# A change to a kernel

A Trainium2 kernel in raw Bass. Each change is traced through the code before it is run; then its result is given, and at the end why.

## The inputs

From the reference program:

~~~python
kernel_name = 'mk_seq_postln_d1_jaxref_r4_9dc92a'
_drawn_inputs = setup_inputs
def setup_inputs(seed: int=0):
    np.random.seed(seed)
    _w = jnp.asarray
    def _L0_attn_setup():
        import jax, jax.numpy as jnp
        import numpy as np
        D_MODEL = 256
        D_STATE = 64
        EXPAND = 2
        D_INNER = D_MODEL * EXPAND
        DT_RANK = 32
        B, L = (4, 1024)
        key = jax.random.key(seed)
        ks = jax.random.split(key, 8)
        s = lambda fan_in: 1.0 / np.sqrt(fan_in)
        return {'x': jax.random.normal(ks[0], (B, L, D_MODEL), dtype=jnp.float32), 'W_in': jax.random.uniform(ks[1], (2 * D_INNER, D_MODEL), minval=-s(D_MODEL), maxval=s(D_MODEL)), 'conv_w': jax.random.uniform(ks[2], (D_INNER, 1, 4), minval=-s(4), maxval=s(4)), 'conv_b': jax.random.uniform(ks[3], (D_INNER,), minval=-s(4), maxval=s(4)), 'W_x': jax.random.uniform(ks[4], (DT_RANK + 2 * D_STATE, D_INNER), minval=-s(D_INNER), maxval=s(D_INNER)), 'W_dt': jax.random.uniform(ks[5], (D_INNER, DT_RANK), minval=-s(DT_RANK), maxval=s(DT_RANK)), 'b_dt': jax.random.uniform(ks[6], (D_INNER,), minval=-s(DT_RANK), maxval=s(DT_RANK)), 'W_out': jax.random.uniform(ks[7], (D_MODEL, D_INNER), minval=-s(D_INNER), maxval=s(D_INNER))}
    _L0_attn_in = _L0_attn_setup()
    def _L0_ffn_setup():
        import jax, jax.numpy as jnp
        import numpy as np
        E = 16
        K = 4
        NG = 4
        TG = 2
        SCALE = 2.5
        NORM_TOPK = True
        H = 256
        I = 128
        SH_I = I * 2
        B, S = (2, 512)
        key = jax.random.key(seed)
        ks = jax.random.split(key, 9)
        def w(k, shape, fan_in):
            return jax.random.normal(k, shape, jnp.float32) * (1.0 / np.sqrt(fan_in))
        return {'hidden_states': jax.random.normal(ks[0], (B, S, H), jnp.float32), 'gate_w': w(ks[1], (E, H), H), 'gate_bias': jnp.zeros((E,), jnp.float32), 'Wg': w(ks[2], (E, I, H), H), 'Wu': w(ks[3], (E, I, H), H), 'Wd': w(ks[4], (E, H, I), I), 'Ws_g': w(ks[5], (SH_I, H), H), 'Ws_u': w(ks[6], (SH_I, H), H), 'Ws_d': w(ks[7], (H, SH_I), SH_I)}
    _L0_ffn_in = _L0_ffn_setup()
    _d = {'L0_attn_x': _L0_attn_in['x'], 'L0_attn_W_in': _L0_attn_in['W_in'], 'L0_attn_conv_w': _L0_attn_in['conv_w'], 'L0_attn_conv_b': _L0_attn_in['conv_b'], 'L0_attn_W_x': _L0_attn_in['W_x'], 'L0_attn_W_dt': _L0_attn_in['W_dt'], 'L0_attn_b_dt': _L0_attn_in['b_dt'], 'L0_attn_W_out': _L0_attn_in['W_out'], 'L0_ffn_gate_w': _L0_ffn_in['gate_w'], 'L0_ffn_gate_bias': _L0_ffn_in['gate_bias'], 'L0_ffn_Wg': _L0_ffn_in['Wg'], 'L0_ffn_Wu': _L0_ffn_in['Wu'], 'L0_ffn_Wd': _L0_ffn_in['Wd'], 'L0_ffn_Ws_g': _L0_ffn_in['Ws_g'], 'L0_ffn_Ws_u': _L0_ffn_in['Ws_u'], 'L0_ffn_Ws_d': _L0_ffn_in['Ws_d']}
    _x0 = _d['L0_attn_x']
    _d['L0_attn_x'] = jax.random.normal(jax.random.fold_in(jax.random.key(seed), 1), (2, 2048, 256), dtype=_x0.dtype)
    del _x0
    return _d
def setup_inputs(seed=0):
    import zlib
    import numpy as np
    out = dict(_drawn_inputs(seed))
    spreads = {'L0_ffn_gate_bias': (0.0, 0.1)}
    factors = {'L0_attn_W_x': 6.592, 'L0_attn_W_dt': 6.322, 'L0_attn_b_dt': 5.03}
    for name, (base, spread) in spreads.items():
        noise = np.random.default_rng([zlib.crc32(name.encode()), seed]).standard_normal(out[name].shape)
        drawn = base * np.exp(spread * noise) if base else spread * noise
        out[name] = jnp.asarray(drawn.astype(out[name].dtype))
    for name, factor in factors.items():
        out[name] = (out[name] * factor).astype(out[name].dtype)
    return out
~~~

## The kernel

This version passes the check below. Parts that the changes do not touch are left out, as marked.

~~~python
import concourse.bass as bass
from concourse import mybir
from contextlib import ExitStack
P = 128
F32 = mybir.dt.float32
F32R = mybir.dt.float32r
BF16 = mybir.dt.bfloat16
I32 = mybir.dt.int32
ALU = mybir.AluOpType
ACT = mybir.ActivationFunctionType
AX_X = mybir.AxisListType.X
EPS = 1e-5
SCALE = 2.5
TOP = 4
# ... lines 15 to 18 left out
def mamba_moe(nc, x_tok, x_T, w_in_T, conv_w, conv_b, w_x_T, w_dt_T, b_dt, w_out_T,
              gate_w_T, gate_bias, wg_T, wu_T, wd_T, ws_g_T, ws_u_T, ws_d_T, out, seq_len):
    N, D = x_tok.shape
# ... lines 22 to 24 left out
    E, _, I = wg_T.shape
# ... lines 26 to 28 left out
    SUB = T // P
# ... lines 30 to 34 left out
    HT = NT // HALVES
# ... lines 36 to 39 left out
    NTILES = -(-(N * TOP + E * (P - 1)) // P // (SUB * RING)) * SUB * RING
# ... lines 41 to 50 left out
    with ExitStack() as ctx:
# ... lines 52 to 55 left out
        psum = ctx.enter_context(nc.psum_tensor("psum", [P, 8, T], F32))
# ... lines 57 to 121 left out
        before = p1sb("before", [P, NG, NG])
# ... lines 123 to 164 left out
        y_in = [p2sb(f"y_in{i}", [P, TOP, D]) for i in range(SUB)]
        y_out += y_in[0:2]
# ... lines 167 to 171 left out
        y_in += [sb(f"y_in{SUB + i}", [P, TOP, D], F32, p3) for i in range(LATE_IN)]
        sb("between", [P, E * D + RING * SUB * ROW], F32, p3)
        y_in += [sb(f"y_in{SUB + i}", [P, TOP, D], F32, p3) for i in range(LATE_IN, 2 * LATE_IN)]
# ... lines 175 to 178 left out
        names = """w_in_x_in w_in_z_in w_x_in w_dt_in w_out_in gate_in w_sgu_in w_sd_in consts_in bias_in
# ... lines 180 to 182 left out
            xc_done m_done
            wx_mm dt_hi dt_lo dt_ones wdt_mm abs_done exp_done ln_done sp_done y_done
            wout_mm ln_in bn bn_mv norm_step norm_ready x1_done xt_mm x1T_h x1T_l
            logit_mm logit_out gate_mm gate_sum gate_exp route_step sel_done rank_mm routed sent0 sent1 sent2
            sgu_mm ssilu h_done sd_mm res_done
            raw_in0 raw_in1 table_step table_mm table_done pad_at_done pad_ready pads_out w_high w_low w_stored gu_hi_in d_hi_in
            tile_in0 tile_in1 tile_in2 tile_in3 t_mm t_h t_l gu_mm g_silu e_mul at_mm a_h a_l y_mm
            y_evac y_id_done y_sent0_0 y_sent1_0 y_sent2_0 y_sent3_0 y_sent0_1 y_sent1_1 y_sent4_1 y_sent5_1
            y_in0 y_in1 y_in2 y_in3 y_in4 y_in5 y_in6 y_in7 y_in8 y_in9 y_in10 y_in11 y_in12 y_in13 y_in14 y_in15
            y_in16 y_in17 y_in18 y_in19 y_paired y_total
            y_used0 y_used1 y_used2 y_used3 y_paired_dve y_summed last_step cut_done
            o_bn o_agg o_norm o_ready o_done o_done_dve stored""".split()
        s = {n: sem(n) for n in names}
        def at_least_alone(eng, name, n):
            if isinstance(n, int):
                return at_least(eng, name, n)
            n = eng.to_reg(n)
            eng.wait_ge(s["ones_ready"], 1)
            eng.wait_ge(s[name], n)
        def at_least(eng, name, n):
            if isinstance(n, int) and n <= 0:
                return
            eng.wait_ge(s[name], n)
        TABLE_STEPS = (10, 35)
        def table_bank(h, i):
            at = (3 * SUB + 1) * E + i * LISTED[h]
            return psum[0:1, (2, 4)[h], at:at + LISTED[h]]
        NORM_STEPS = 11
        NQ = NTILES // SUB
        def quad(j, u):
            return RING * j + u, u % RING, j + u // RING, u % 2
        def table_values(eng, table, q, most):
            return nc.values_load_multi_w_load_instructions(
                table[0:1, bass.ds(SUB * q, SUB)], engines=(eng.engine,), min_val=0, max_val=most,
                skip_runtime_bounds_check_because="the table is clamped to these bounds")[1]
        def quads_done(tokens):
            return min(-(-(-(-(tokens * TOP + E * (P - 1)) // P)) // SUB), NQ)
        def is_first(j, u):
            return isinstance(j, int) and j == 0 and u == 0
        EQS, BQ = EARLY // SUB, MOST_DONE // SUB
        HQ, HB = FIRST_DONE // SUB, FIRST_DONE // SUB // RING
        NB = NTILES // SUB // RING
        HG = HT
        assert NB - HG >= HB and EARLY < FIRST_DONE
        def half_of(j, u):
            return int((j if isinstance(j, int) else j.min_val) * RING + u >= HQ)
        def each_quad(iteration):
            for q in range(NQ):
                iteration(0, q)
        LAG = 5
        def block_beside(q):
            n = q - HQ - LAG
            return [(b // SUB, b % SUB) for b in range(BESIDE) if b * (NQ - HQ - LAG) // BESIDE == n]
        BESIDE = SUB * HG
        LATE_BLOCKS = range(SUB * HG, SUB * 2 * HG)
        MOST_BLOCKS, LAST_BLOCKS = LATE_BLOCKS[:SUB * (HG - 1)], LATE_BLOCKS[SUB * (HG - 1):]
# ... lines 239 to 249 stand in the diff
                return RING + u - (NQ - 2)
            return u % RING if half_of(j, u) == 0 else u % 2
        def y_left(eng, j, u):
            q, slot, turn, par = quad(j, u)
            if isinstance(q, int) and q < 0:
                return
            if half_of(j, u) == 0:
                at_least(eng, f"y_sent{slot}_0", 16 * SUB * (turn + 1))
            else:
                at_least(eng, f"y_sent{par}_1", 16 * SUB * (RING // 2 * (turn - HB) + slot // 2 + 1))
        def out_free(eng, j, u):
            if u >= NQ - 2:
                return
            y_left(eng, j, u - (RING if half_of(j, u) == 0 or half_of(j, u - 2) == 0 else 2))
        def results_sent(eng, h, end):
            for b in range((RING, 2)[h]):
                at_least(eng, f"y_sent{b}_{h}", 16 * SUB * (end // RING if h == 0 else (min(end, NQ - 2) - HQ) // 2))
            for q in range(NQ - 2, end):
                at_least(eng, f"y_sent{out_slot(0, q)}_{h}", 16 * SUB)
        def late_slot(b):
            return SUB + b - SUB * HG
        def sum_of(g, i):
            return psum[:, 2 * (g - HG) + i // 2, (i % 2) * D:(i % 2 + 1) * D]
        GU_COLS, D_COLS = KD * 2 * I, D
        GU_PIECES, PIECES = E * GU_COLS // WCOLS, (E * GU_COLS + E * D_COLS) // WCOLS
        def piece(i, gu, d):
            if i < GU_PIECES:
                n = WCOLS // GU_COLS
                return gu[:, i * n:(i + 1) * n, :, :].rearrange("p e k i -> p (e k i)")
            n, i = WCOLS // D_COLS, i - GU_PIECES
            return d[:, i * n:(i + 1) * n, :].rearrange("p e d -> p (e d)")
        RAW_FIRST = E // 2
        PIECES_OF = [(0, 1, 2, 3), (4, 5, 6, 7), (8,), (9,), (10,), (11,)] + [()] * (NT - 6)
        assert sum(map(len, PIECES_OF)) == PIECES
        def up_bank(q):
            return 0 if q <= DEEP or (q - DEEP) % 2 == 0 else 2
        def x_turned(q, k):
            if q >= DEEP + 2:
                return psum[:, 5, :]
            return psum[:, 2 if k == 0 else 1 if q == 0 else 5, :]
        TABLE_TILE = HT + 2
        GU_FREE, D_FREE = (5, 13), 8
        LATE_GATE, LATE_RANKS, LATE_SENDS, LATE_TABLE = 0, 3, 3, 6
        DEEP = 5
        PADS_AT = (9, 10, 11, 11)
        HALO_STEPS = 5
        PAIRS = KI // 2
        def x_bank(c):
            return c % 2
        DT_BANK = 2
        SPARE_BANK = 6
        def dt_bank(t, c):
            if c < 2:
                return 4 + c
            return c - 2 if t == NT - 1 else 4 + c if t == 0 else 2 + c
        def z_bank(c):
# ... lines 306 to 309 left out
        def _(sp_):
# ... lines 311 to 383 left out
            def load_gu(first, end):
                sp_.dma_start(ew_gu_hi[:, first:end, :, :].rearrange("p e k i -> p (e k i)").bitcast(F32),
                              gu_hi_buf[:, first * GU_COLS:end * GU_COLS]).then_inc(s["gu_hi_in"], 16)
            def load_d(first, end):
                sp_.dma_start(ew_d_hi[:, first:end, :].rearrange("p e d -> p (e d)").bitcast(F32),
                              d_hi_buf[:, first * D_COLS:end * D_COLS]).then_inc(s["d_hi_in"], 16)
            def load_weights_up():
                at_least(sp_, "w_stored", 16 * PIECES)
                load_gu(0, GU_FREE[0])
                at_least(sp_, "m_done", KI * NT)
                at_least(sp_, "wx_mm", NT)
                load_gu(GU_FREE[0], GU_FREE[1])
                at_least(sp_, "wdt_mm", KI * NT)
                at_least(sp_, "w_low", PIECES)
                load_gu(GU_FREE[1], E)
            def load_weights_down():
                at_least(sp_, "wout_mm", 2 * NT)
                at_least(sp_, "sent2", 16 * SUB * TOP * len(range(2, NT, ROWS)))
                load_d(D_FREE, E)
                at_least(sp_, "sgu_mm", KS * NT)
                load_d(0, D_FREE)
            def load_results(g, i, u, n):
                at_least(sp_, f"y_used{u}", n - 1)
                sp_.dma_start(y_in[u][:, :, :], y_buf.rearrange("(n p k) d -> p n k d", k=TOP, p=P)
                              [:, bass.ds(SUB * g + i, 1), :, :].squeeze(1)).then_inc(s[f"y_in{u}"], 16)
            def load_tiles(j, u):
                q, slot, turn, _ = quad(j, u)
                if isinstance(q, int) and q == EQS:
                    at_least(sp_, "pads_out", 16 * (1 + E))
                    rows_sent(NT)
                    at_least(sp_, "table_done", 4)
                if is_first(j, u - 2):
                    load_weights_up()
                at_least(sp_, "y_id_done", 2 * SUB * (q - RING + 1))
                at_least(sp_, "t_mm", KD * (q - RING + 1))
                for i, first in enumerate(table_values(sp_, tile_at, q, IDLE)):
                    sp_.dma_start(tiles_in[:, slot, i, :], x_buf[bass.ds(first, P), :]) \
                       .then_inc(s[f"tile_in{slot}"], 16)
                if q - 1 == HQ + LAG:
                    results_sent(sp_, 0, HQ)
                for g, i in block_beside(q - 1):
                    load_results(g, i, i, g + 1)
                if q == RING - 1:
                    load_weights_down()
                for g in range(EQ):
                    if PADS_AT[g] == q:
                        at_least(sp_, "pad_at_done", 1)
                        pads(g)
            each_quad(load_tiles)
            def load_late(blocks):
                for b in blocks:
                    load_results(b // SUB, b % SUB, late_slot(b), 1)
            for g, i in block_beside(NQ - 1):
                load_results(g, i, i, g + 1)
            results_sent(sp_, 1, BQ)
            at_least(sp_, "gu_mm", NQ)
            load_late(MOST_BLOCKS)
# ... lines 441 to 449 stand in the diff
        @block.gpsimd
        def _(pool):
            nc.gpsimd.memset(ident[:, :], 0.0).then_inc(s["id_zero"], 1)
            pool.wait_ge(s["id_zero"], 1)
            nc.gpsimd.affine_select(out=ident[:, :], in_=ident[:, :], compare_op=ALU.not_equal, fill=1.0,
                                    base=0, pattern=[[-1, P]], channel_multiplier=1).then_inc(s["id_ready"], 1)
            nc.gpsimd.memset(tri[:, :], 1.0).then_inc(s["tri_one"], 1)
            pool.wait_ge(s["tri_one"], 1)
            nc.gpsimd.affine_select(out=tri[:, :], in_=tri[:, :], compare_op=ALU.is_gt, fill=0.0,
                                    base=0, pattern=[[1, P]], channel_multiplier=-1).then_inc(s["tri_ready"], 1)
            nc.gpsimd.memset(ones[:, :], 1.0).then_inc(s["ones_ready"], 1)
            nc.gpsimd.memset(before[:, :, :], 1.0).then_inc(s["before_one"], 1)
            pool.wait_ge(s["before_one"], 1)
            nc.gpsimd.affine_select(out=before[:, :, :], in_=before[:, :, :], compare_op=ALU.is_gt, fill=0.0,
                                    base=0, pattern=[[1, NG], [-1, NG]], channel_multiplier=0) \
                     .then_inc(s["before_ready"], 1)
            nc.gpsimd.iota(tok_row[:, :], pattern=[[TOP * (P - 1), SUB]], base=-1, channel_multiplier=TOP,
                           allow_small_or_imprecise_dtypes=True).then_inc(s["const_ready"], 1)
            nc.gpsimd.iota(counts[:, 0, :], pattern=[[CAP, E]], base=0, channel_multiplier=0,
                           allow_small_or_imprecise_dtypes=True).then_inc(s["const_ready"], 1)
            nc.gpsimd.iota(tile_no[:, :], pattern=[[0, 1]], base=0, channel_multiplier=1,
                           allow_small_or_imprecise_dtypes=True).then_inc(s["const_ready"], 1)
            nc.gpsimd.memset(pad_row[:, 0:D + E], 0.0)
            nc.gpsimd.memset(pad_row[:, D + E:ROW], float(TOP * N)).then_inc(s["pad_ready"], 1)
            def halo(t):
                n = HALO_STEPS * t
                at_least(pool, "halo_in", KI * t)
                at_least(pool, "halo_added", PAIRS * t)
                nc.gpsimd.tensor_tensor(halo_kept[:, :, :], halo_x[:, :, :],
                                        keep[:, bass.ds(t, 1)].unsqueeze(2).to_broadcast([P, KI, HALO]),
                                        ALU.mult).then_inc(s["halo_step"], 1)
                at_least(pool, "halo_step", n + 1)
                for h, k in ((halo_3, 0), (halo_2, 1), (halo_1, 2)):
                    nc.gpsimd.tensor_tensor(h[:, :, :], halo_kept[:, :, k:HALO],
                                            taps[:, :, k:k + 1].to_broadcast([P, KI, HALO - k]), ALU.mult) \
                             .then_inc(s["halo_step"], 1)
                at_least(pool, "halo_step", n + 3)
                nc.gpsimd.tensor_tensor(halo_3[:, :, 0:2], halo_3[:, :, 0:2], halo_2[:, :, :], ALU.add) \
                         .then_inc(s["halo_step"], 1)
                at_least(pool, "halo_step", n + HALO_STEPS)
                nc.gpsimd.tensor_tensor(halo_3[:, :, 0:1], halo_3[:, :, 0:1], halo_1[:, :, :], ALU.add) \
                         .then_inc(s["halo_done"], 1)
            def gate_product(t, chunks):
                at_least(pool, "wout_mm", 2 * t)
                for c in chunks:
                    at_least(pool, "xc_done", KI * t + c + 1)
                    at_least(pool, "z_evac", KI * t + c + 1)
                    nc.gpsimd.tensor_tensor(m[:, c, :], xc[:, c, :], zs[:, c, :], ALU.mult).then_inc(s["m_done"], 1)
            def send(t, blocks=range(SUB)):
                at_least_alone(pool, "routed", t + 1)
                at_least_alone(pool, "x1_done", SUB * (t + 1))
                for b in blocks:
                    for k in range(TOP):
                        nc.gpsimd.indirect_dma_start(
                            out=x_buf, out_offset=bass.IndirectOffsetOnAxis(ap=row_id[t % ROWS][:, b, k:k + 1], axis=0),
                            in_=row[t % ROWS][:, b, :], in_offset=None).then_inc(s[f"sent{t % ROWS}"], 16)
# ... lines 506 to 549 left out
        def _(pe):
# ... lines 551 to 645 left out
            def ranks(t, logits_read):
# ... lines 647 to 649 left out
                first, end = 2 * SUB * E, (3 * SUB + 1) * E
                pe.matmul(psum[:, 3, first:end], tri[:, :], sel_5[:, :, :].rearrange("p b e -> p (b e)"),
                          start=True, stop=False)
                for b in range(SUB):
                    mm = pe.matmul(psum[:, 3, first + (b + 1) * E:end].rearrange("p (b e) -> p b e", e=E), ones[:, :],
                                   sel[:, b:b + 1, :].to_broadcast([P, SUB - b, E]), start=False, stop=b == SUB - 1)
                if t == NT - 1:
                    at = end
                    for b in range(CUTS[-1]):
                        n = sum(cut > b for cut in CUTS)
# ... lines 660 to 671 left out
            def table_mm(h):
                at_least(pe, "table_step", sum(TABLE_STEPS[:h + 1]))
# ... lines 674 to 750 left out
            def tile_experts(q):
                return table_values(pe, tile_e, q, E - 1)
# ... lines 753 to 766 left out
            def gate_up(j, u, experts):
# ... lines 768 to 775 left out
                for i, e in enumerate(experts):
# ... lines 777 to 791 left out
            def down(j, u, experts):
                q, slot, turn, par = quad(j, u)
                if is_first(j, u):
                    at_least(pe, "d_hi_in", 32)
                    at_least(pe, "res_done", 2 * NT)
                at_least(pe, "a_l", q + 1)
                at_least(pe, "y_evac", q)
                for i, e in enumerate(experts):
                    o = psum[:, 6 + i // 2, (i % 2) * D:(i % 2 + 1) * D]
                    r = slice(i * P, (i + 1) * P)
                    w_hi, w_lo = (w[:, bass.ds(e, 1), :].squeeze(1) for w in (ew_d_hi, ew_d_lo))
                    pe.matmul(o, a_hi[:, r], w_hi, start=True, stop=False)
                    pe.matmul(o, a_hi[:, r], w_lo, start=False, stop=False)
                    mm = pe.matmul(o, a_lo[:, r], w_hi, start=False, stop=True)
                mm.then_inc(s["y_mm"], 1)
            def iteration(j, u):
                q = u
                if q < DEEP:
                    turn_x(j, u + 2)
                    if q == 1:
                        shared_down(NT - 1)
                    if q >= 1:
                        down(j, u - 1, tile_experts(q - 1))
                    experts = tile_experts(q + 1)
                    turn_act(j, u)
                    gate_up(j, u + 1, experts)
                else:
                    if q + 2 < NQ:
                        turn_x(j, u + 2, range(0, 1))
                    if q + 1 < NQ:
                        gate_up(j, u + 1, tile_experts(q + 1))
                    if q == LATE_TABLE:
                        at_least(pe, "a_l", q)
                        table_mm(1)
                    experts = tile_experts(q - 1)
                    if q + 1 == NQ:
                        turn_act(j, u)
                    at_least(pe, "a_l", q)
                    at_least(pe, "y_evac", q - 1)
                    if q + 2 < NQ:
                        turn_x(j, u + 2, range(1, KD))
                    down(j, u - 1, experts)
                    if q == LATE_TABLE:
                        at_least(pe, "table_done", 4)
                    if q + 1 < NQ:
                        turn_act(j, u)
                if q == 0:
                    shared_up(NT - 1, 1)
                if q == LATE_RANKS:
                    ranks(NT - 1, NT)
            t = NT - 1
            dt_out(t, range(KI))
            table_mm(0)
            at_least(pe, "logit_out", t)
            ranks(t - 2, t - 1)
            shared_down(t - 2, range(2, SUB))
            shared_up(t - 1, 0)
            at_least(pe, "routed", t - 1)
            gate_turn(t - 1)
            out_proj_by_pairs(t)
            at_least(pe, "table_done", 2)
            turn_x(0, 0)
            shared_up(t - 1, 1)
            transposes(t)
            shared_down(t - 1)
            ranks(t - 1, t)
            gate_up(0, 0, tile_experts(0))
            gate(t)
            turn_x(0, 1)
# ... lines 861 to 868 stand in the diff
                    at_least(pe, f"y_in{u}", 16)
                else:
                    terms = TOP // 2
                    at_least(pe, "y_paired", PAIRED.index(b) + 1)
                if b == LAST_BLOCKS[0]:
                    at_least(pe, "y_evac", NQ)
                mm = pe.matmul(sum_of(b // SUB, b % SUB), ident[:, :], res[:, b, :], start=True, stop=False)
                for k in range(terms):
# ... lines 877 to 882 stand in the diff
            def split_x(t):
                at_least(act, "xT_in", 16 * (t + 1))
                at_least(act, "x_mm", KI * t)
                at_least(act, "z_mm", KI * t)
                A(x_hi[:, :, :], xT[:, :, :], ACT.Copy).then_inc(s["x_hi_done"], 1)
            def conv_in(t, chunks):
                for c in chunks:
                    at_least(act, "x_mm", KI * t + c + 1)
                    at_least(act, "halo_done", t + 1)
                    at_least(act, "m_done", KI * (t - 1) + c + 1)
                    at_least(act, "wx_mm", t)
                    A(xc[:, c, :], psum[:, x_bank(c), :], ACT.Identity, bias=cbias[:, c:c + 1],
                      scale=taps[:, c, HALO:HALO + 1]).then_inc(s["x_evac"], 1)
                    A(halo_x[:, c, :], psum[:, x_bank(c), T - HALO:T], ACT.Copy).then_inc(s["halo_in"], 1)
            def silu_z(t, chunks):
                for c in chunks:
                    at_least(act, "z_mm", KI * t + c + 1)
                    at_least(act, "m_done", KI * (t - 1) + c + 1)
                    A(zs[:, c, :], psum[:, z_bank(c), :], ACT.Silu).then_inc(s["z_evac"], 1)
            def silu_xc(t, chunks):
                for c in chunks:
                    at_least(act, "halo_added", PAIRS * t + c // 2 + 1)
                    A(xc[:, c, :], xc[:, c, :], ACT.Silu).then_inc(s["xc_done"], 1)
            def dt_high(t):
                at_least(act, "wx_mm", t + 1)
                at_least(act, "wdt_mm", KI * t)
                A(dt[0:3 * R, :], psum[0:3 * R, DT_BANK, :], ACT.Copy).then_inc(s["dt_hi"], 1)
            def abs_part(t, chunks):
                for c in chunks:
                    at_least(act, "wdt_mm", KI * t + c + 1)
                    at_least(act, "y_done", PAIRS * t)
                    A(sp[:, c, :], psum[:, dt_bank(t, c), :], ACT.Abs).then_inc(s["abs_done"], 1)
            def log_part(t, chunks):
                for c in chunks:
                    at_least(act, "abs_done", KI * t + c + 1)
                    A(sp[:, c, :], sp[:, c, :], ACT.Exp, scale=-1.0).then_inc(s["exp_done"], 1)
                for c in chunks:
                    at_least(act, "exp_done", KI * t + c + 1)
                    A(sp[:, c, :], sp[:, c, :], ACT.Ln, bias=1.0).then_inc(s["ln_done"], 1)
            def normalize(t):
                at_least(act, "norm_ready", t + 1)
                at_least(act, f"sent{t % ROWS}", 16 * SUB * TOP * (t // ROWS))
                at_least(act, "res_done", 2 * (t - ROWS + 1))
                for b in range(SUB):
                    A(row[t % ROWS][:, b, 0:D], xtok[:, b, :], ACT.Identity, bias=shift[:, b:b + 1],
                      scale=rstd[:, b:b + 1]).then_inc(s["x1_done"], 1)
            def x1T_high(t):
                at_least(act, "sgu_mm", KS * t)
                at_least(act, "logit_mm", t)
                for k in range(KD):
                    at_least(act, "xt_mm", KD * t + k + 1)
                    A(x1T_hi[:, k, :], psum[:, 4 + k, :], ACT.Copy).then_inc(s["x1T_h"], 1)
            def gate_out(t):
                at_least(act, "logit_mm", t + 1)
                A(logits[:, :], psum[0:2 * E, 3, :], ACT.Copy).then_inc(s["logit_out"], 1)
            def gate_exp(t):
# ... lines 939 to 1010 left out
            silu_z(0, range(0, 2))
            conv_in(0, range(2, 3))
            silu_z(0, range(2, 3))
            act.wait_ge(s["w_dt_in"], 80)
            A(wdt[:, :], wdt_f, ACT.Copy).then_inc(s["wdt_h"], 1)
            silu_xc(0, range(0, 2))
            conv_in(0, range(3, KI))
            silu_z(0, range(3, KI))
            split_x(1)
            silu_xc(0, range(2, KI))
            dt_high(0)
            act.wait_ge(s["gate_in"], 16)
            A(gw_hi, gw[:, :, :], ACT.Copy).then_inc(s["gw_h"], 1)
            act.wait_ge(s["win_l"], 2)
            act.wait_ge(s["wdt_l"], 1)
            nc.scalar.preload_act_table_set("natural_log_exp_and_others")
            first_tile()
            act.wait_ge(s["wsgu_l"], 1)
            for t in range(1, NT - 1):
                tile(t, t < NT - 2)
            def x_high(j, u, k):
                q, slot, turn, par = quad(j, u)
                at_least(act, "t_mm", KD * q + k + 1)
                at_least(act, "gu_mm", q - 1)
                A(t_hi[par][:, k, :], x_turned(q, k), ACT.Copy).then_inc(s["t_h"], 1)
            def gate_silu(j, u):
                q, slot, turn, par = quad(j, u)
                at_least(act, "gu_mm", q + 1)
                at_least(act, "e_mul", q)
                A(g_act[:, :, :], psum[:, up_bank(q):up_bank(q) + 2, :].rearrange("p a (b i) -> p (a b) i", i=2 * I)[:, :, 0:I],
                  ACT.Silu).then_inc(s["g_silu"], 1)
            def act_high(j, u):
                q, slot, turn, par = quad(j, u)
                at_least(act, "at_mm", q + 1)
                at_least(act, "y_mm", q)
                A(a_hi[:, :], psum[:, 4, :], ACT.Copy).then_inc(s["a_h"], 1)
            def result(j, u):
                q, slot, turn, par = quad(j, u)
                at_least(act, "y_mm", q + 1)
                out_free(act, j, u)
                at_least(act, "y_id_done", 2 * SUB * (q + 1))
                for i in range(SUB):
                    ins = A(y_out[out_slot(j, u)][:, i, :], psum[:, 6 + i // 2, (i % 2) * D:(i % 2 + 1) * D], ACT.Copy,
                            scale=y_w[:, q % IDS, i:i + 1])
                ins.then_inc(s["y_evac"], 1)
            def result_rows(j, u):
                q, slot, turn, par = quad(j, u)
                y_left(act, j, u - IDS)
                for i, e in enumerate(table_values(act, tile_e, q, E - 1)):
                    A(y_ids[:, q % IDS, i:i + 1], tiles_in[:, slot, i, bass.ds(D + E + e, 1)], ACT.Copy) \
                     .then_inc(s["y_id_done"], 1)
                    A(y_w[:, q % IDS, i:i + 1], tiles_in[:, slot, i, bass.ds(D + e, 1)], ACT.Copy) \
                     .then_inc(s["y_id_done"], 1)
            def store(first, end):
                at_least(act, "o_done", end)
                act.dma_start(out.rearrange("(n p) d -> p n d", p=P)[:, first:end, :],
                              res[:, first:end, :]).then_inc(s["stored"], 16)
            def out_norm(k):
                first, end = NORMS[k]
                at_least(act, "o_ready", k + 1)
                for b in range(first, min(end, ACT_NORMED)):
                    g, i = b // SUB, b % SUB
# ... lines 1073 to 1081 stand in the diff
                q = u
                if q < DEEP:
                    gate_silu(j, u)
                    if q == 0:
                        gate_out(NT - 1)
                        for k in range(KD):
                            x_high(j, u + 1, k)
                        shared_silu(NT - 1, 0)
                    for k in range(KD):
                        x_high(j, u + 2, k)
                    if q >= 1:
                        result(j, u - 1)
                    act_high(j, u)
                    result_rows(j, u)
                    if q == 0:
                        shared_silu(NT - 1, 1)
                    if q == LATE_GATE:
                        gate_exp(NT - 1)
                else:
                    if q == DEEP:
                        gate_silu(j, u)
                    else:
                        act_high(j, u - 1)
                    if q + 2 < NQ:
                        x_high(j, u + 2, 0)
                    if q > DEEP:
                        result(j, u - 2)
                    if q == DEEP:
                        result_rows(j, u)
                    if q + 1 < NQ:
                        result_rows(j, u + 1)
                    if q + 1 < NQ:
                        gate_silu(j, u + 1)
                    if q + 2 < NQ:
                        x_high(j, u + 2, 1)
            t = NT - 1
            gate_out(t - 1)
            abs_part(t, range(0, 2))
            log_part(t, range(0, 2))
            abs_part(t, range(2, KI))
            log_part(t, range(2, KI))
            gate_exp(t - 1)
            shared_silu(t - 1, 0)
            at_least(act, "wout_mm", 2 * NT)
            at_least(act, "w_stored", 16 * PIECES)
            at_least(act, "w_low", PIECES)
            for k in range(KD):
                x_high(0, 0, k)
            shared_silu(t - 1, 1)
            normalize(t)
            x1T_high(t)
            each_quad(iteration)
            act_high(0, NQ - 1)
            result(0, NQ - 2)
            result(0, NQ - 1)
            for k in range(len(NORMS)):
                out_norm(k)
        @block.vector
        def _(dve):
# ... lines 1141 to 1372 left out
            def second_rows():
# ... lines 1374 to 1386 left out
                assert table_n[0] == sum(TABLE_STEPS), table_n
            def table_out(h):
                at_least(dve, "table_mm", h + 1)
                for i, v in enumerate((tile_e, tile_at)):
                    first = sum(LISTED[:h])
# ... lines 1392 to 1509 left out
            def block_sum(g, i, u, n):
                x2 = res[:, bass.ds(SUB * g + i, 1), :].squeeze(1)
                y = y_in[u]
                at_least(dve, f"y_in{u}", 16 * n)
# ... lines 1514 to 1521 left out
            def aggregate(k, blocks):
                first = NORMS[k][0]
                for b in blocks:
                    at_least(dve, "o_bn", b + 1)
                    V.bn_aggr(o_mv[:, b - first, :], o_stats[:, b - first, :]).then_inc(s["o_agg"], 1)
            def norm(k, aggregated=0):
                first, end = NORMS[k]
                n, steps = end - first, NORM_STEPS * k
                aggregate(k, range(first + aggregated, end))
                at_least(dve, "o_agg", end)
                V.tensor_scalar(o_var[:, 0:n], o_mv[:, 0:n, 1], EPS, None, ALU.add).then_inc(s["o_norm"], 1)
                dve.wait_ge(s["o_norm"], steps + 1)
                if k >= 2:
                    at_least(dve, "o_done", NORMS[k - 2][1])
                rstd, shift = o_rstd[k % 2][:, 0:n], o_shift[k % 2][:, 0:n]
                inverse_root(o_var[:, 0:n], o_half_bits[:, 0:n], rstd, o_root_z[:, 0:n], o_root_h[:, 0:n],
                             "o_norm", steps + 1)
                V.scalar_tensor_tensor(shift, o_mv[:, 0:n, 0], -1.0, rstd, ALU.mult, ALU.mult) \
                 .then_inc(s["o_ready"], 1)
            def late(q):
# ... lines 1542 to 1557 left out
            def iteration(j, u):
                q = u
                weigh(j, u)
                if q < DEEP:
# ... lines 1562 to 1570 left out
                    act_low(j, u)
                    if q == 0:
                        shared_act(NT - 1, 1)
                    late(q)
                else:
                    if q > DEEP:
                        act_low(j, u - 1)
                    if q + 1 == NQ:
                        act_low(j, u)
                    if q + 2 < NQ:
                        turned_low(j, u + 2, 0)
                    late(q)
                    if q + 2 < NQ:
                        turned_low(j, u + 2, 1)
            t = NT - 1
            table_out(0)
            residual(t - 2)
            place(t - 2)
            softplus(t, 0)
            gate_logits(t - 1)
            softplus(t, 1)
            for i in PIECES_OF[TABLE_TILE - 1]:
                weights_low(i)
            route(t - 1)
            shared_act(t - 1, 0)
            pick(t - 1)
            norm_in(t, range(0, 2))
            layer_norm(t)
            shared_act(t - 1, 1)
            at_least(dve, "w_stored", 16 * PIECES)
            for k in range(KD):
                turned_low(0, 0, k)
            choose(t - 1)
            x1T_low(t)
            place(t - 1)
            residual(t - 1)
            each_quad(iteration)
            norm(0)
            def pair(b):
                u = late_slot(b)
                at_least(dve, f"y_in{u}", 16)
                V.tensor_tensor(y_in[u][:, 0:2, :], y_in[u][:, 0:2, :], y_in[u][:, 2:4, :], ALU.add) \
                 .then_inc(s["y_paired"], 1)
            def total_stats(b, first):
                at_least(dve, "y_total", min(b - SUB * HG + 2 - b % 2, len(LATE_BLOCKS) - 1))
                V.bn_stats(o_stats[:, b - first, :], sum_of(b // SUB, b % SUB)).then_inc(s["o_bn"], 1)
            at_least(dve, "o_ready", 1)
            first, end = NORMS[1]
            for n, b in enumerate(MOST_BLOCKS[2:]):
                pair(b)
                if n >= 3 and first + n - 3 < end:
                    total_stats(first + n - 3, first)
            for b in range(first + n - 2, end):
                total_stats(b, first)
            norm(1)
            first = NORMS[2][0]
# ... lines 1627 to 1636 stand in the diff
            V.tensor_tensor(y_in[u][:, 0, :], y_in[u][:, 0, :], y_in[u][:, 1, :], ALU.add).then_inc(s["last_step"], 1)
            total_stats(LAST_BLOCKS[1], first)
            dve.wait_ge(s["last_step"], 1)
            V.tensor_tensor(res[:, ON_DVE, :], res[:, ON_DVE, :], y_in[u][:, 0, :], ALU.add).then_inc(s["last_step"], 1)
            total_stats(LAST_BLOCKS[2], first)
# ... lines 1642 to 1648 stand in the diff
                i = b - first
                V.tensor_scalar(res[:, b, :], res[:, b, :] if b == ON_DVE else sum_of(b // SUB, b % SUB),
                                o_rstd[0][:, i:i + 1], o_shift[0][:, i:i + 1],
                                ALU.mult, ALU.add).then_inc(s["o_done_dve"], 1)
_ORDER = ("x_tok x_T w_in_T conv_w conv_b w_x_T w_dt_T b_dt w_out_T gate_w_T gate_bias "
          "wg_T wu_T wd_T ws_g_T ws_u_T ws_d_T").split()
def kernel(L0_attn_x, L0_attn_W_in, L0_attn_conv_w, L0_attn_conv_b, L0_attn_W_x, L0_attn_W_dt, L0_attn_b_dt,
           L0_attn_W_out, L0_ffn_gate_w, L0_ffn_gate_bias, L0_ffn_Wg, L0_ffn_Wu, L0_ffn_Wd, L0_ffn_Ws_g,
           L0_ffn_Ws_u, L0_ffn_Ws_d):
    import numpy as np
    import concourse.bacc as bacc
    from concourse import mybir as mb
    from concourse.bass_utils import run_bass_kernel_spmd
    x = np.asarray(L0_attn_x)
    batch, seq, d = x.shape
    x = x.reshape(batch * seq, d)
    per_channel = lambda v: np.asarray(v).reshape(-1, 128).T
    laid = {
        "x_tok": x, "x_T": x.T,
        "w_in_T": np.asarray(L0_attn_W_in).T,
        "conv_w": np.asarray(L0_attn_conv_w).reshape(-1, 128, 4).transpose(1, 0, 2),
        "conv_b": per_channel(L0_attn_conv_b),
        "w_x_T": np.asarray(L0_attn_W_x).T,
        "w_dt_T": np.asarray(L0_attn_W_dt).T,
        "b_dt": per_channel(L0_attn_b_dt),
        "w_out_T": np.asarray(L0_attn_W_out).T,
        "gate_w_T": np.asarray(L0_ffn_gate_w).T,
        "gate_bias": np.asarray(L0_ffn_gate_bias).reshape(1, -1),
        "wg_T": np.asarray(L0_ffn_Wg).transpose(0, 2, 1),
        "wu_T": np.asarray(L0_ffn_Wu).transpose(0, 2, 1),
        "wd_T": np.asarray(L0_ffn_Wd).transpose(0, 2, 1),
        "ws_g_T": np.asarray(L0_ffn_Ws_g).T,
        "ws_u_T": np.asarray(L0_ffn_Ws_u).T,
        "ws_d_T": np.asarray(L0_ffn_Ws_d).T,
    }
    nc = bacc.Bacc("TRN2", target_bir_lowering=False, num_devices=1)
    arrays, args = {}, []
    for name in _ORDER:
        a = np.ascontiguousarray(laid[name])
        arrays[f"in_{name}"] = a
        args.append(nc.dram_tensor(f"in_{name}", a.shape, mb.dt.from_np(a.dtype), kind="ExternalInput").ap())
    out = nc.dram_tensor("out_dram", x.shape, mb.dt.from_np(x.dtype), kind="ExternalOutput").ap()
    mamba_moe(nc, *args, out, seq)
    got = run_bass_kernel_spmd(nc, [arrays], core_ids=[0]).results[0]["out_dram"]
    return got.reshape(batch, seq, d)
~~~

## The check

Each version is built for the chip and then run in the instruction-level simulator with its race detector on. The run must end, and the outputs must be finite and agree with the reference within bounds. A version can fail by a data race, a semaphore race, a deadlock, NaN or inf, wrong values, a read of memory that it has not written, or a refusal by the build. The simulator fills memory that was never written with NaN and refuses most reads of bytes that still belong to an earlier tile.

## Change 1, to the kernel above

~~~diff
--- before.py
+++ after.py
@@ -239,11 +239,12 @@
         DIRECT = MOST_BLOCKS[0:2]
         ON_DVE = LAST_BLOCKS[-1]
         PAIRED = [*MOST_BLOCKS[2:], *LAST_BLOCKS]
-        NORMS = ((0, BESIDE), (SUB * HG, SUB * (HG + 2)), (SUB * (HG + 2), SUB * 2 * HG))
+        EARLIER = 2
+        NORMS = ((0, BESIDE), (SUB * HG, LAST_BLOCKS[0] - EARLIER), (LAST_BLOCKS[0] - EARLIER, SUB * 2 * HG))
         assert max(b - a for a, b in NORMS) <= NORMED
-        ACT_NORMED = SUB * (2 * HG - 1)
-        STORED_AT = {3: ((0, 4),), 7: ((4, 8),), 11: ((8, 12),), 23: ((12, 16), (16, 20), (20, 24)),
-                     27: ((26, 28),)}
+        ACT_NORMED = LAST_BLOCKS[0] + 1
+        STORED_AT = {3: ((0, 4),), 7: ((4, 8),), 11: ((8, 12),), 15: ((12, 16),), 19: ((16, 20),), 23: ((20, 24),),
+                     25: ((24, 26),)}
         STORES = sum(map(len, STORED_AT.values())) + 3
         def out_slot(j, u):
             if u >= NQ - 2:
@@ -441,9 +442,9 @@
             for first, end in zip((0, *CUTS), (*CUTS, SUB)):
                 results_sent(sp_, 1, quads_done((NT - 1) * T + end * P))
                 load_late(LAST_BLOCKS[first:end])
-            for b, name, n in ((ACT_NORMED - SUB, "o_done", ACT_NORMED - 2), (ACT_NORMED, "o_done_dve", 2),
-                               (ACT_NORMED + 2, "o_done_dve", 4)):
-                at_least(sp_, name, n)
+            for b in range(NORMS[2][0], NORMS[2][1], 2):
+                at_least(sp_, "o_done", min(b + 2, ACT_NORMED))
+                at_least(sp_, "o_done_dve", b + 2 - ACT_NORMED)
                 sp_.dma_start(out.rearrange("(n p) d -> p n d", p=P)[:, b:b + 2, :],
                               res[:, b:b + 2, :]).then_inc(s["stored"], 16)
             at_least(sp_, "stored", 16 * STORES)
@@ -861,8 +862,7 @@
             shared_up(t, 0)
             gate_turn(t)
             each_quad(iteration)
-            down(0, NQ - 1, tile_experts(NQ - 1))
-            for b in LATE_BLOCKS[:-1]:
+            def late_sum(b):
                 u = late_slot(b)
                 terms = TOP
                 if b in DIRECT:
@@ -877,6 +877,11 @@
                     mm = pe.matmul(sum_of(b // SUB, b % SUB), ident[:, :], y_in[u][:, k, :], start=False,
                                    stop=k == terms - 1)
                 mm.then_inc(s["y_total"], 1)
+            experts = tile_experts(NQ - 1)
+            late_sum(LATE_BLOCKS[0])
+            down(0, NQ - 1, experts)
+            for b in LATE_BLOCKS[1:-1]:
+                late_sum(b)
         @block.scalar
         def _(act):
             A = nc.scalar.activation
@@ -1073,9 +1078,6 @@
                     A(res[:, b, :], sum_of(g, i) if g >= HG else res[:, b, :], ACT.Identity,
                       bias=o_shift[k % 2][:, b - first:b - first + 1],
                       scale=o_rstd[k % 2][:, b - first:b - first + 1]).then_inc(s["o_done"], 1)
-                    if b == NORMS[1][1] - 1:
-                        for late in LAST_BLOCKS:
-                            at_least(act, f"y_in{late_slot(late)}", 16)
                     for a, z in STORED_AT.get(b, ()):
                         store(a, z)
             def iteration(j, u):
@@ -1627,10 +1629,9 @@
             at_least(dve, "o_ready", 2)
             for n, b in enumerate(LAST_BLOCKS):
                 pair(b)
-                if n < 2:
-                    total_stats(first + 2 * n, first)
-                    total_stats(first + 2 * n + 1, first)
-                    aggregate(2, range(first + 2 * n, first + 2 * n + 2))
+                if n < EARLIER:
+                    total_stats(first + n, first)
+                    aggregate(2, range(first + n, first + n + 1))
             u = late_slot(ON_DVE)
             total_stats(LAST_BLOCKS[0], first)
             at_least(dve, "y_paired", len(PAIRED))
@@ -1642,7 +1643,7 @@
             dve.wait_ge(s["last_step"], 2)
             aggregate(2, LAST_BLOCKS[0:2])
             V.bn_stats(o_stats[:, ON_DVE - first, :], res[:, ON_DVE, :]).then_inc(s["o_bn"], 1)
-            norm(2, 6)
+            norm(2, EARLIER + 2)
             dve.wait_ge(s["o_ready"], len(NORMS))
             first, end = NORMS[-1]
             for b in range(ACT_NORMED, end):
~~~

### Trace

**Step 1. The hunks.**
- Hunk 1: `NORMS` is split at `LAST_BLOCKS[0] - EARLIER`; `ACT_NORMED` and `STORED_AT` change. Touches `o_stats`, `o_mv`, `o_rstd`, `o_done`, `stored`.
- Hunk 2: SP's last stores become a loop waiting on `o_done` and `o_done_dve`.
- Hunks 3 and 4: the late loop becomes `late_sum`; block 16 is summed before `down(0, NQ - 1, ...)`. Touches bank 0, `y_in4`, `y_total`, PE registers.
- Hunk 5: ScalarE loses its waits on the `y_in` semaphores of the last blocks.
- Hunks 6 and 7: VectorE's statistics and aggregate counts for the third norm change.

**Step 2. Numbers.** N=4096, T=512, SUB=4, NT=8, HT=HG=4, E=16. The `RING` line is left out; `tile_in0..3` shows 4. `NTILES` is 144 and NQ is 36. `BESIDE` is 16, `LATE_BLOCKS` 16..31, `MOST_BLOCKS` 16..27, `LAST_BLOCKS` 28..31, `ON_DVE` 31. `NORMS` goes from (0,16),(16,24),(24,32) to (0,16),(16,26),(26,32). The longest is still 16, so the `NORMED` assertion holds as before. `ACT_NORMED` goes from 28 to 29.

**Step 3. Do the stores cover every block, and does the count agree?** ScalarE stores six 4-block ranges over 0..23 and then (24,26): seven DMAs. SP's loop runs b=26, 28, 30: three. `STORES` is 7+3=10, which agrees.
- b=26: `o_done`>=28; the DVE value is -1, which `at_least` skips. Blocks 26 and 27 are ScalarE's.
- b=28: `o_done`>=29 and `o_done_dve`>=1, for block 28 by ScalarE and 29 by VectorE.
- b=30: `o_done_dve`>=3, for blocks 30 and 31.

VectorE's loop `range(ACT_NORMED, end)` is 29, 30, 31, so 3 is reached. ScalarE makes 29 `o_done` increments in block order. Closed.

**Step 4. Can block 16 be summed before the last `down`?** `late_sum(16)` waits for `y_in4`>=16. SP issues that load after `results_sent(sp_, 1, BQ)` and `gu_mm`>=36. Would `BQ` include quad 35, whose result comes from the delayed `down`? `MOST_DONE` is left out, but `quads_done(3584)` gives ceil(16368/128)=128 tiles, 32 quads, as the bound for 28 blocks. Quads up to 31 do not need `down(35)`: the loop's last trip has already issued `down(34)`. ScalarE's trip 35 runs `result(33)`, and `act_high(35)` needs only `y_mm`>=35. No cycle follows from the printed lines.

**Step 5. Is bank 0 free at that moment?** `sum_of(4,0)` is bank 0, columns 0..255. `up_bank(35)` is 0, since 35-5 is even, so `gate_silu(35)` and the product read banks 0 and 1. At q=35 the PE issues `turn_act(0, 35)` first, which transposes the product of those reads; its wait lines are left out, but its operand exists only after them. `down(34)` uses banks 6 and 7. Block 17 then starts a new group in bank 0, clearing written bits only after block 16's group is complete. The residual in `res` was already required by `res_done` in the first `down`.

The expert registers are loaded before `late_sum` and used after it; the earlier table read adds no hazard. `y_total` keeps its order 16, 17, ..., 30.

**Step 6. Removed `y_in` waits.** ScalarE's normalisation reads `sum_of` and writes `res`, never `y_in`. Its data order comes from `o_ready`, which follows statistics that waited for `y_total`. The removal affects store timing only.

**Step 7. VectorE statistics.** In the second norm, n runs 0..9: n=3 takes block 16, n=9 takes 22, and the tail `range(23, 26)` takes 23..25. Block 25 needs `y_total`>=10, available from pairs up to 25. After `o_ready`>=2, pair 28 is followed by statistics of 26 (`y_total`>=12) and its aggregate (`o_bn`>=27); pair 29 by block 27. Then 28 and 29 need 14, block 30 needs 15. The aggregate of 28 and 29 needs `o_bn`>=30. `norm(2, 4)` aggregates 30 and 31, bringing `o_agg` to 32. Reuse of `o_stats` and `o_mv` is behind `o_ready`, and reuse of `o_rstd[0]` behind `o_done`>=16. Counts close.

**Step 8. Do ScalarE and VectorE share a bank?** In the second norm ScalarE reads blocks 16..25, banks 0..4, while VectorE takes statistics from 26 on, banks 5..7. That is separate.

In the third, ScalarE reads 26, 27 and 28: `sum_of(7,0)` is `psum[:, 6, 0:256]`. VectorE's loop starts with block 29: `sum_of(7,1)` is `psum[:, 6, 256:512]`. Both are bank 6 over all partitions. Before the change ScalarE stopped at 27 (bank 5) and VectorE began at 28 (bank 6).

Does anything order the pair? ScalarE waits for `o_ready`>=3; VectorE waits for the same value. Neither waits for the other: `o_done` is awaited on SP and in `norm`, and `o_done_dve` only on SP. The Trainium skill's PSUM page says ScalarE and VectorE accesses to one bank and quadrant collide even as two reads of disjoint columns, and asks for a semaphore guard by bank.

Step 8's timing side: VectorE reads block 29 first, while ScalarE goes through 26 and 27 first. By the VectorE page's cycle table that is about 390 ns against over 700 ns, so overlap in time is unlikely; but no semaphore enforces it.

**Step 9. Weighing.** Stores, norm counts, the early bank 0 sum and the semaphore values close. What remains is the unordered pair on bank 6, blocks 28 and 29. A detector that goes by ordering at bank level would report it; one that ignores two reads, or looks only at real overlap, would let it through. The forecast is a PSUM bank conflict, with a pass nearly as likely.

Verdict before the run: it fails with a data race (chance of passing: 48 in 100).

### Result

The version failed with a data race.

~~~text
PsumBankConflict: PSUM bank conflict (core 0): Activation READ(psum) and the earlier DVE READ(psum) both use PSUM bank 6, partitions 0-31, and nothing orders them: the earlier instruction is DVE instruction #1109 and engine Activation is only synchronized with DVE instructions through #1108.
Prior Instruction I-16592 : DVE TensorScalarPtr wait:S[o_ready]>=3 out=[dt.float32@res_set+7424:[[8192, 128], [1, 256]]] in=[dt.float32@psum_set+3328:[[4096, 128], [1, 256]], dt.float32@row0_set+291:[[1152, 128], [1, 1]], dt.float32@row0_set+323:[[1152, 128], [1, 1]]] op0=AluOpType.mult reverse0=False op1=AluOpType.add reverse1=False apply_transpose=False is_tensor_scalar_addr=False is_scalar_tensor_tensor=False is_tensor_tensor_scan=False negate_second_output=False  update:S[o_done_dve]++1
Current Instruction I-14334 : ACT Activation out=[dt.float32@res_set+7168:[[8192, 128], [1, 256]]] in=[dt.float32@psum_set+3072:[[4096, 128], [1, 256]], dt.float32@row0_set+322:[[1152, 128], [1, 1]], dt.float32@row0_set+290:[[1152, 128], [1, 1]], 0] func=ActivationFunctionType.Identity  update:S[o_done]++1
~~~

## Trying a fix

Step 8 found it: psum_set+3072 is block 28, read by Activation, and +3328 is block 29, read by DVE, both bank 6. `ACT_NORMED = LAST_BLOCKS[0] + 1` splits the bank. The engine boundary must fall between banks; a cross-engine wait would instead serialise the reads.

~~~diff
--- before.py
+++ after.py
@@ -243,5 +243,5 @@
         NORMS = ((0, BESIDE), (SUB * HG, LAST_BLOCKS[0] - EARLIER), (LAST_BLOCKS[0] - EARLIER, SUB * 2 * HG))
         assert max(b - a for a, b in NORMS) <= NORMED
-        ACT_NORMED = LAST_BLOCKS[0] + 1
+        ACT_NORMED = LAST_BLOCKS[0]
         STORED_AT = {3: ((0, 4),), 7: ((4, 8),), 11: ((8, 12),), 15: ((12, 16),), 19: ((16, 20),), 23: ((20, 24),),
                      25: ((24, 26),)}
~~~

ScalarE now ends with blocks 26 and 27 in bank 5; VectorE takes 28 and 29 in bank 6, 30 in bank 7 and 31 from `res`. The store loop follows: `o_done` 28 for b=26, then `o_done_dve` 2 and 4, both reached by four increments. `STORES` stays 10, and the new norm split and early sum stay. The failing run had already reached the last norm, so the main remaining risk is a fault in the last stores. Chance of passing: 92 in 100.

The patched version passed the check.

The run confirms the cause: with blocks 28 and 29 of bank 6 both normalised on VectorE the check passes, though the patched version was not run on a chip. The shared bank is gone, so the fault is cured without added order. It gives up block 28's normalisation on ScalarE; the stores, norm split and early sum stay, untested alone. "The engine boundary must fall between banks" is too strong: an ordering wait would also be legal.

## Why change 1 failed

The rule comes from the Trainium skill's PSUM page: accesses by two engines to one bank and quadrant must be ordered, two reads of disjoint columns included. Before the change the split at 28 protected these lines: ScalarE ended in bank 5 and VectorE began in bank 6.

On a chip only a real overlap collides. The cycle table makes it unlikely, but no semaphore excludes it (not run).

The trace in hindsight. The forecast was right, and step 8 decided it. Two lists of waits are short: in step 4 `act_high(35)` also waits for `at_mm`>=36, and step 8 leaves out that ScalarE's own `store` waits for `o_done`. Neither wait orders the pair on bank 6.

The result settles step 9's doubt: the checker counts two reads, and goes by order rather than overlap. "a pass nearly as likely" was a guess about that. Steps 4 and 5 leaned on left-out lines (`MOST_DONE`, `turn_act`). The patched version keeps the early sum of block 16 and the new norm bounds, so the check accepts those.

To carry over. When a change moves the split of PSUM blocks between ScalarE and VectorE, map the blocks on both sides of the split to banks. If one bank holds blocks of both engines in the same quadrant, look for an ordering between the two accesses, even where both are reads.
